# A change to a kernel

A Trainium2 kernel in raw Bass. Each change is traced through the code before it is run; then its result is given, and at the end why.

## The inputs

From the reference program:

~~~python
kernel_name = 'mk_flamingo_gated_d4_seqx_r8_6d53f1'
~~~

The reference program's inputs, by name, type and shape:

~~~text
x: float32 [16, 256, 128]
ctx_1024: float32 [16, 64, 128]
mask_Bx1xSxS2_ik1: int32 [16, 1, 256, 64]
g_xattn: float32 [4]
g_ffn: float32 [4]
L0_xattn_WQ: float32 [16, 128, 64]
L0_xattn_WK: float32 [16, 128, 64]
L0_xattn_WV: float32 [16, 128, 64]
L0_xattn_WO: float32 [1024, 128]
L0_ffn_weight: float32 [128, 128]
L0_ffn_bias: float32 [128]
L0_ffn_delta_w: float32 [128, 4]
L0_ffn_delta_act: float32 [1]
L1_xattn_Wv: float32 [8, 8]
L1_xattn_Wk: float32 [8, 8]
L1_xattn_Wq: float32 [8, 8]
L1_ffn_proj: float32 [128, 16]
L1_ffn_C1: float32 [16, 64]
L1_ffn_Win1: float32 [129, 64]
L1_ffn_Wout1: float32 [512, 64]
L1_ffn_C2: float32 [16, 64]
L1_ffn_Win2: float32 [513, 64]
L1_ffn_Wout2: float32 [128, 64]
L2_xattn_w_sim: float32 [384]
L2_xattn_b_sim: float32 [1]
L2_xattn_W_qv: float32 [512, 128]
L2_xattn_b_qv: float32 [128]
L2_ffn_input_ids: int32 [2, 64]
L2_ffn_gate_w: float32 [16, 128]
L2_ffn_gate_b: float32 [16]
L2_ffn_w13: float32 [16, 128, 128]
L2_ffn_w2: float32 [16, 128, 64]
L2_ffn_w13_s: float32 [128, 128]
L2_ffn_w2_s: float32 [128, 64]
L3_xattn_Wq: float32 [128, 128]
L3_xattn_bq: float32 [128]
L3_xattn_Wk: float32 [128, 128]
L3_xattn_bk: float32 [128]
L3_xattn_Wv: float32 [128, 128]
L3_xattn_bv: float32 [128]
L3_xattn_Wp: float32 [128, 128]
L3_xattn_bp: float32 [128]
L3_ffn_Wg: float32 [128, 8]
L3_ffn_W_in: float32 [8, 128, 512]
L3_ffn_W_out: float32 [8, 256, 128]
~~~

## The kernel

This version passes the check below. Parts that the changes do not touch are left out, as marked.

~~~python
import concourse.bass as bass
from concourse import mybir
from contextlib import ExitStack
class Steps:
    def __init__(self, eng, sem):
        self.eng, self.sem, self.n, self.base = eng, sem, 0, 0
    def __call__(self, ins):
        ins.then_inc(self.sem, 1)
        self.n += 1
        self.eng.wait_ge(self.sem, self.base + self.n)
    def loop(self, start, end, per, body):
        before = self.n
# ... lines 13 to 17 left out
def flamingo_stack(nc, A, out):
    f32, bf16, i32, u32 = mybir.dt.float32, mybir.dt.bfloat16, mybir.dt.int32, mybir.dt.uint32
    ALU, ACT, AX = mybir.AluOpType, mybir.ActivationFunctionType, mybir.AxisListType
    MUL, ADD, SUB, MAX, MIN = ALU.mult, ALU.add, ALU.subtract, ALU.max, ALU.min
    ds = bass.ds
    B, S, D, T = 16, 256, 128, 64
    NT = B * S // 128
    H, HD = 16, D // 16
    TPG = 4
    NG = NT // TPG
    BPG = TPG * 128 // S
    GW = TPG * 128
    HT = H * T
# ... lines 31 to 38 left out
    with ctx:
# ... lines 40 to 48 left out
        mean, rstd = sb("mean", [128, NT]), sb("rstd", [128, NT])
        lnt = sb("lnt", [128, 4, NT])
        ctxT = sb("ctxT", [128, B * T])
        big_a, big_b = sb("big_a", [128, B * HT]), sb("big_b", [128, B * HT])
        att = sb("att", [128, 4 * HT])
        probs = att[:, 0:2 * HT].rearrange("p (j n) -> p j n", j=2)
        probsT = att[:, 2 * HT:4 * HT].rearrange("p (j n) -> p j n", j=2)
        vals = sb("vals", [128, 8, 128])
        xn = sb("xn", [128, 2, TPG, D])
        xnT = sb("xnT", [128, 2, GW])
# ... lines 59 to 64 left out
        ident = sb("ident", [128, 128])
# ... lines 66 to 71 left out
        msplit, msplitT = sb("msplit", [128, 2, 128], bf16), sb("msplitT", [128, S], bf16)
# ... lines 73 to 85 left out
        wq0, wq0T = sb("wq0", [128, D]), sb("wq0T", [128, D])
# ... lines 87 to 89 left out
        psum = ctx.enter_context(nc.psum_tensor("bank", [128, 8 * 512], f32))
        bank = [psum[:, 512 * i:512 * (i + 1)] for i in range(8)]
# ... lines 92 to 99 left out
        g_built, stats_ready = sem("g_built"), sem("stats_ready")
        biased, masked = sem("biased"), sem("masked")
        layer_done = sem("layer_done")
# ... lines 103 to 125 left out
        att_sems, narrow = Att(), Narrow()
        front_sems = Front()
        q_done, q_xT, q_xT_evac, q_o, q_o_read = sem("q_done"), sem("q_xT"), sem("q_xT_evac"), sem("q_o"), sem("q_o_read")
        SHIFTED, HALVED, EARLY = 3, 6, 7
        def turned_to(g, half=1):
            return 2 * g + half + 1 if g < HALVED else HALVED + g + 1
        def readied(g):
            return SHIFTED + g
# ... lines 134 to 173 left out
        def scratch(store, at, parts, *shape):
            n = 1
            for k in shape:
                n *= k
            v = store[0:parts, at:at + n]
            names = " ".join("abcd"[:len(shape)])
            return v.rearrange(f"p ({names}) -> p {names}", **dict(zip("abcd", shape))) if len(shape) > 1 else v
# ... lines 181 to 202 left out
        u2, g2, rb = scratch(big_a, 12288, 128, NG, D), scratch(big_a, 14336, 128, B * T), scratch(big_a, 6144, 96, B * T)
        rb3, w2x = big_a[0:96, 15360:15360 + B * T // 2].bitcast(bf16), scratch(big_a, 15872, 128, 3, 32)
# ... lines 205 to 245 left out
        notmask = big_a[:, B * S:B * S * 3 // 2].bitcast(bf16).rearrange("p (b s) -> p b s", b=B)
        pT = att[:, 0:2 * HT].rearrange("p (i c s) -> p i c s", i=4, c=2)
        qT = vals[:, 4:8, :].rearrange("p (n a) d -> p n (a d)", n=2)
        SETTLED, FIRST_NORMED, FIRST_SIMILAR = NT - TPG, 3 * TPG, 5 * TPG
# ... lines 250 to 255 stand in the diff
        small = scratch(big_a, 4096, 128, 8, NT)
        a4, aT = scratch(big_a, 4352, 128, TPG, 128), scratch(big_a, 4864, 48, GW)
        g1s, g2s, z1s, z2s = (scratch(big_a, 5376 + 512 * k, 128, GW) for k in range(4))
        estats = scratch(big_a, 7424, 128, NT, 6)
# ... lines 260 to 265 left out
        g1, g3 = (store[:, 0:B * HT // 2].rearrange("p (b n) -> p b n", b=B) for store in (big_b, big_a))
        @block.sync
        def _(sp):
            for dst, src in ((wkT, "wkT0"), (wqT, "wqT0")):
                sp.dma_start(dst, A[src]).then_inc(dma_wqk, 16)
            for dst, src in ((wvT, "wvT0"), (wo, "wo0")):
                sp.dma_start(dst, A[src]).then_inc(dma_wvo, 16)
            sp.dma_start(ctxT[:, :], A["ctxT"]).then_inc(dma_ctx, 16)
            sp.dma_start(x[:, 0:TPG, :], A["x"][:, 0:TPG, :]).then_inc(dma_x_first, 16)
            for dst, src in ((head_of, "head_of"), (tg, "gates"), (ident, "ident"), (identb, "identb"), (tri, "tri"),
                             (onesb, "onesb")):
                sp.dma_start(dst[:, :], A[src]).then_inc(dma_const, 16)
# ... lines 278 to 345 left out
        def _(pe):
# ... lines 347 to 369 left out
            def layer1_key(n):
# ... lines 371 to 374 left out
                src = ctxT[:, n * 512:(n + 1) * 512] if n < 2 else keys_mid[n % 2]
# ... lines 376 to 380 left out
            def half_transposes(g, half):
                pe.wait_ge(q_done, 2 * g + 2)
                for j in range(2):
                    mm = nc.tensor.transpose(bank[6][:, j * 128:(j + 1) * 128], xn[:, 1, 2 * half + j], ident[:, :])
                mm.then_inc(q_xT, 1)
            def half_products(g, half):
                pe.wait_ge(q_xT_evac, turned_to(g, half))
                if g or half:
                    pe.wait_ge(q_o_read, turned_to(g, half) - 1)
                for j in range(2):
                    at = (2 * half + j) * 128
                    mm = nc.tensor.matmul(bank[7][:, (1 + j) * 128:(2 + j) * 128], xnT[:, 1, at:at + 128], wq0T[:, :],
                                          start=True, stop=True)
                mm.then_inc(q_o, 1)
            def attention0(s, G):
# ... lines 396 to 423 left out
                def shift(b):
# ... lines 425 to 430 left out
                def values(b):
                    for r in (1, 0):
                        if b and r == 0:
                            pe.wait_ge(s.o_read, 2 * b)
                        for par in range(2):
                            mm = nc.tensor.matmul(bank[4 + r][64 * par:64 * par + 64, :], ctxT[:, b * T:(b + 1) * T],
                                                  wvo[:, par, 4 * r:4 * r + 4], start=True, stop=True)
                        mm.then_inc(s.v, 1)
# ... lines 439 to 475 left out
                for b in range(B):
# ... lines 477 to 485 left out
                    pe.wait_ge(s.normed, 2 * b + 1)
# ... lines 487 to 490 left out
                    if b > 4:
# ... lines 492 to 497 stand in the diff
                    chunk_transposes(1, 0)
# ... lines 499 to 505 left out
                    if b + 1 < B:
# ... lines 507 to 513 stand in the diff
                def to_features(b):
                    pe.wait_ge(s.xn, t0 + b + 1)
                    if b and not wide:
                        pe.wait_ge(s.xT_evac, t0 + b)
# ... lines 518 to 520 left out
                        pe.wait_ge(s.p_read, b - 3)
                    if b == 2 and wide:
# ... lines 523 to 529 stand in the diff
                    dst = bank[7][:, S:2 * S] if b < 2 else bank[6][:, 0:S]
                    nc.tensor.matmul(dst, wblk[:, 1], xnT[:, b % 2, 0:S], start=True, stop=True).then_inc(s.q, 1)
                def natural(b, j):
                    pe.wait_ge(s.q_evac if wide else s.xT_evac, b + 1)
                    if b or j:
                        pe.wait_ge(s.free, 2 * t0 + 2 * b + j)
                    if b and j == 0 and wide:
                        pe.wait_ge(s.nmT_evac, t0 + b)
# ... lines 538 to 549 left out
                def turned(b):
                    if b:
# ... lines 552 to 558 stand in the diff
                            nc.tensor.matmul(bank[i][:, c * S:(c + 1) * S], G[rows_i, b, at:at + 128], feat(b)[rows_i, :],
                                             start=c == 0, stop=False, skip_group_check=True)
# ... lines 561 to 566 left out
                def maxima_transposes(b):
                    pe.wait_ge(s.split, t0 + b + 1)
                    if not wide:
                        pe.wait_ge(s.xT_evac, min(b + 2, B))
                    nmT = (bank[4][:, 0:128] if wide else bank[6][:, S:S + 128]).bitcast(bf16)
                    for j in range(2):
                        mm = nc.tensor.transpose(nmT[:, j * 128:(j + 1) * 128], msplit[:, j], identb[:, :])
                    mm.then_inc(s.nmT, 1)
                def shift(b):
                    pe.wait_ge(s.nmT_evac, t0 + b + 1)
                    for c in range(2):
                        for i in range(4):
                            rows_i = slice(32 * i, 32 * i + 8)
                            mm = nc.tensor.matmul(bank[i][:, c * S:(c + 1) * S], sel[rows_i, c * 128:(c + 1) * 128],
                                                  msplitT[rows_i, :], start=False, stop=True, skip_group_check=True)
                    mm.then_inc(s.shifted, 1)
                def values(b):
                    if wide:
# ... lines 585 to 590 stand in the diff
                    for a in range(2):
                        mm = nc.tensor.matmul(bank[5 if wide else 0][64 * a:64 * a + 64, 0:128], ctxT[:, b * T:(b + 1) * T], wblk[:, 2],
                                              start=True, stop=True)
                    mm.then_inc(s.v, 1)
                def weighted(b):
# ... lines 596 to 601 stand in the diff
                            mm = nc.tensor.matmul(bank[7][32 * i:32 * i + 32, c * S:(c + 1) * S], vz[:, b % 2, 2 * i + c],
                                                  pT[:, i, c], start=True, stop=True)
# ... lines 604 to 642 left out
                        ranks((b - 2) // 2, bank[6][:, 400:472])
                    projection(b)
# ... lines 645 to 659 stand in the diff
                        if b + 2 < B:
                            to_features(b + 2)
                        if b + 1 < B:
                            values(b + 1)
# ... lines 664 to 672 left out
                def layer3():
                    last = NC2 * NG - LAG
# ... lines 675 to 714 left out
                    ranks(NB3 - 1, bank[3][:, 0:72])
# ... lines 716 to 730 stand in the diff
                                     start=k == 0, stop=False)
                nc.tensor.matmul(dst.rearrange("p (a k d) -> p a k d", a=1, k=4), ones[:, :],
# ... lines 733 to 752 stand in the diff
                    for k in range(2):
                        mm = nc.tensor.matmul(bank[4 + k], notmask[halves[k], 0, 0:128], negI[halves[k], :],
                                              start=False, stop=True)
# ... lines 756 to 781 stand in the diff
                    for j in range(TPG):
                        mm = nc.tensor.transpose(bank[0][:, j * 128:(j + 1) * 128], a4[:, j], ident[:, :])
                    mm.then_inc(r_aT, 1)
                def features(g):
                    if g in (0, 1, 2):
                        pe.wait_ge(front_sems.xn, g + 1)
                    else:
                        pe.wait_ge(r_xn, g - 2)
                    if g > 1:
                        pe.wait_ge(front_sems.xT_evac, g - 1)
# ... lines 792 to 794 left out
                    mm.then_inc(front_sems.xT, 1)
                def logits(g):
                    pe.wait_ge(front_sems.xT_evac, g + 1)
# ... lines 798 to 986 left out
            def warm_array(n, at):
                for _ in range(n):
                    nc.tensor.matmul(bank[at][:, :], identb[:, :], negI[:, :], start=True, stop=True)
# ... lines 990 to 1006 left out
                    pe.wait_ge(front_sems.xn, F2S["xn"] + g + 1)
# ... lines 1008 to 1015 left out
                    pe.wait_ge(front_sems.xT_evac, F2S["xT_evac"] + g + 1)
# ... lines 1017 to 1067 left out
            def experts3():
                chunks = CHUNKS3
                def features(q):
# ... lines 1071 to 1076 left out
                    mm.then_inc(m.xT, 1)
                def up(q):
                    ex, i, n = chunks[q]
                    pe.wait_ge(m.xT_evac, T3 + q + 1)
# ... lines 1081 to 1090 left out
                def down(q):
                    ex, i, n = chunks[q]
                    pe.wait_ge(e.act, e3["act"] + 2 * q + 2)
                    if q:
                        pe.wait_ge(e.o_read, e3["o_read"] + q)
# ... lines 1096 to 1106 left out
                    up(q)
                    down(q - 1)
# ... lines 1109 to 1118 stand in the diff
            mumoe(features_s, similarities)
            pe.wait_ge(dma_w[1], 4 * 16)
            pe.wait_ge(dma_blk, 32)
            down2 = experts2(similarity_turns)
            pe.wait_ge(g_built, 2 * B)
# ... lines 1124 to 1129 left out
        def _(act):
            def fold_weights():
                for n in range(0, 8, 2):
                    act.wait_ge(kernel0_mm, n + 1)
                    act.wait_ge(kernel0_evac, n)
                    src = bank[n][:, :]
                    if n < 4:
                        nc.scalar.copy(wqkT[:, 4 * n:4 * n + 4], src.rearrange("p (h d) -> p h d", h=4)).then_inc(kernel0_evac, 1)
# ... lines 1138 to 1156 left out
            def ffn_norms(g):
                act.wait_ge(att_sems.ready, readied(g))
                if g > 1:
                    act.wait_ge(q_done, 2 * g - 2)
                for j in range(TPG):
                    t = TPG * g + j
                    ins = nc.scalar.activation(unrounded[:, g % 2, j], x[:, t], ACT.Identity, bias=lnt[:, 2, t:t + 1],
                                               scale=rstd[:, t:t + 1])
                ins.then_inc(q_normed, 1)
# ... lines 1166 to 1175 left out
            def attention0(s):
# ... lines 1177 to 1186 left out
                def feature_evac(b):
                    act.wait_ge(s.xT, b + 1)
                    nc.scalar.copy(xnT[:, 0, 0:S], bank[6][:, 0:S]).then_inc(s.xT_evac, 1)
# ... lines 1190 to 1192 left out
                def maxima_evac(b):
                    act.wait_ge(s.nmT, b + 1)
                    nc.scalar.copy(msplitT[:, 0:128], bank[6][:, S:S + 64].bitcast(bf16)).then_inc(s.nmT_evac, 1)
# ... lines 1196 to 1229 left out
                for b in range(B):
# ... lines 1231 to 1246 left out
                    turned_evac(b, 0)
# ... lines 1248 to 1253 stand in the diff
                    turned_evac(b, 3)
            def narrow_attention(L, s, scale):
                wide, t0 = L == 3, 0 if L == 1 else B
                def feature_evac(b):
                    act.wait_ge(s.xT, t0 + b + 1)
                    nc.scalar.copy(xnT[:, (b if wide else b + 1) % 2, 0:S],
                                   bank[7 if wide and b < 2 else 6][:, 0:S]).then_inc(s.xT_evac, 1)
                def query_evac(b):
                    act.wait_ge(s.q, b + 1)
                    nc.scalar.activation(qT[:, b % 2], bank[7][:, S:2 * S] if b < 2 else bank[6][:, 0:S], ACT.Identity,
                                         bias=colb[:, COL_BQ:COL_BQ + 1]).then_inc(s.q_evac, 1)
                def maxima_evac(b):
                    act.wait_ge(s.nmT, t0 + b + 1)
                    nmT = bank[4][:, 0:128] if wide else bank[6][:, S:S + 128]
                    nc.scalar.copy(msplitT[:, :], nmT.bitcast(bf16)).then_inc(s.nmT_evac, 1)
# ... lines 1269 to 1273 left out
                def output_evac(b):
                    act.wait_ge(s.o, t0 + b + 1)
                    nc.scalar.copy(oF.rearrange("p c s -> p (c s)"), bank[7]).then_inc(s.o_evac, 1)
# ... lines 1277 to 1291 stand in the diff
                    if b + 2 < B:
                        feature_evac(b + 2)
# ... lines 1294 to 1303 left out
                    nc.scalar.activation(pr, pr, ACT.Exp).then_inc(k3.softmax, 1)
# ... lines 1305 to 1328 stand in the diff
                    nc.scalar.copy(aT, bank[0][0:48, :]).then_inc(r_aT_evac, 1)
                def rank_gates(g, k):
                    act.wait_ge(r_g, g + 1)
                    nc.scalar.copy((g1s, g2s)[k], bank[1 + k][:, :]).then_inc(r_g_evac, 1)
                def feature_evac(g):
                    act.wait_ge(front_sems.xT, g + 1)
                    nc.scalar.copy(xnT_all[:, g * GW:(g + 1) * GW], bank[4 + g % 2 if g < NG - 1 else 7][:, :]) \
                        .then_inc(front_sems.xT_evac, 1)
# ... lines 1337 to 1418 left out
                    act.wait_ge(front_sems.xT, F2S["xT"] + g + 1)
# ... lines 1420 to 1488 left out
            def ln_roots(n):
                nc.scalar.activation(warm[:, n:n + 1], ones[0:1, 0:1], ACT.Sqrt)
                act.wait_ge(ln_var, n - 1)
                nc.scalar.activation(rstd[:, :], lnt[:, 3], ACT.Sqrt).then_inc(ln_root, 1)
# ... lines 1493 to 1495 left out
            attention0(att_sems)
            quantised_ffn()
            narrow_attention(1, narrow, D ** -0.5)
            act.wait_ge(layer_done, 3)
# ... lines 1500 to 1506 left out
        def _(pool):
            step = Steps(pool, pool_step)
            def spread_keys(G):
                with pool.Fori(0, B) as b:
                    nc.gpsimd.tensor_tensor(G[:, ds(b, 1), :].rearrange("p a (h t) -> p (a h) t", h=H // 2),
                                            khat[:, ds(b * T, T)].unsqueeze(1).broadcast_to([128, H // 2, T]),
                                            head8[:, :].unsqueeze(2).broadcast_to([128, H // 2, T]), MUL).then_inc(g_built, 1)
            def attention_norms(n, s):
# ... lines 1515 to 1524 stand in the diff
                    if 2 * b == SETTLED:
# ... lines 1526 to 1529 left out
                    ins.then_inc(s.xn, 1)
                    if n == 2:
                        pool.wait_ge(s.xn, t0 + b + 1)
# ... lines 1533 to 1539 left out
            def similarity_keys():
                step(nc.gpsimd.memset(w2x, 0.0))
                nc.gpsimd.tensor_copy(w2x[:, :, 0:1], colb[:, COL_W2:COL_W2 + 1].unsqueeze(1).broadcast_to([128, 3, 1])) \
# ... lines 1543 to 1554 stand in the diff
                step(tt(spread, ve, vo, ADD))
                step(ts(spread, spread, 1.0 / D, LN_EPS, MUL, ADD))
                step(tt(square, apart, apart, MUL))
                step(ts(square, square, 0.25, None, MUL))
                step(tt(v, spread, square, ADD))
                step(ts(r.bitcast(i32), v.bitcast(i32), -0.5, float(0x5f3759df), MUL, ADD))
                for _ in range(3):
                    step(tt(apart, r, r, MUL))
# ... lines 1563 to 1570 stand in the diff
                nc.gpsimd.tensor_tensor(blocks, blocks, qsc[:, g % 2, 2, :].unsqueeze(2).broadcast_to([128, 16, 32]),
                                        MUL).then_inc(q_done, 1)
# ... lines 1573 to 1580 left out
            def attention0(s):
                for b in range(B):
                    if b > 1 and b % 2 == 0:
                        statistics0(b // 2 - 1)
                    if b == 3:
# ... lines 1586 to 1592 stand in the diff
                        unscaled((b - 3) // 2)
# ... lines 1594 to 1604 stand in the diff
                step(nc.gpsimd.memset(a4, 0.0))
                step(nc.gpsimd.memset(scan0, 1.0))
                nc.gpsimd.memset(scan0[:, :, 0:1], 0.0).then_inc(pool_set, 1)
                pool.wait_ge(stats_ready, 3)
                def norms(g):
                    pool.wait_ge(front_sems.xT, g - 1)
# ... lines 1611 to 1666 left out
                        pool.wait_ge(front_sems.xT, F2S["xT"] + g - 1)
# ... lines 1668 to 1738 left out
        def _(dve):
            step = Steps(dve, dve_step)
            tensor_scalar, tensor_tensor, stt = (nc.vector.tensor_scalar, nc.vector.tensor_tensor,
# ... lines 1742 to 1744 left out
            def fold_weights():
                for n in range(1, 8, 2):
                    dve.wait_ge(kernel0_mm, n + 1)
                    dve.wait_ge(kernel0_evac, n)
                    src = bank[n][:, :]
# ... lines 1750 to 1775 left out
            def moments_of(tiles):
                me, ve, mo, vo = (part(stats[:, :, k], tiles) for k in (1, 2, 4, 5))
                step(tensor_tensor(part(lnt[:, 0], tiles), me, mo, SUB))
                step(tensor_tensor(part(mean, tiles), me, mo, ADD))
                step(tensor_scalar(part(mean, tiles), part(mean, tiles), 0.5, None, MUL))
                step(tensor_tensor(part(lnt[:, 1], tiles), ve, vo, ADD))
                step(stt(part(lnt[:, 2], tiles), part(lnt[:, 0], tiles), 0.25, part(lnt[:, 0], tiles), MUL, MUL))
            def first_root(tiles):
                v, r = part(lnt[:, 3], tiles), part(rstd, tiles)
                step(stt(v, part(lnt[:, 1], tiles), 1.0 / D, part(lnt[:, 2], tiles), MUL, ADD))
                step(tensor_scalar(v, v, LN_EPS, None, ADD))
                step(tensor_scalar(r.bitcast(i32), v.bitcast(i32), -0.5, float(0x5f3759df), MUL, ADD))
            def better_root(tiles):
                v, r, w = part(lnt[:, 3], tiles), part(rstd, tiles), part(lnt[:, 0], tiles)
                step(tensor_tensor(w, r, r, MUL))
                step(stt(w, w, -0.5, v, MUL, MUL))
                step(stt(r, w, 1.5, r, ADD, MUL))
            def norm(dst, t):
                return tensor_scalar(dst, x[:, t], mean[:, ds(t, 1)], rstd[:, ds(t, 1)], SUB, MUL)
            def residual(n, t, o, out_read, count, tiles=1, statistics=True):
                view = x[:, ds(t, tiles), :]
                gate = tg[:, n // 2 + 4 * (n % 2):n // 2 + 4 * (n % 2) + 1]
                stt(view, o.rearrange("p (j d) -> p j d", d=D), gate, view, MUL, ADD).then_inc(out_read, 1)
                dve.wait_ge(out_read, count)
                if statistics:
                    token_statistics(t, tiles)
# ... lines 1802 to 1805 left out
            def block_scales(g):
                dve.wait_ge(q_normed, g + 1)
                amax, scale, inv = (qsc[:, g % 2, k, :] for k in range(3))
                step(nc.vector.tensor_reduce(amax, unrounded[:, g % 2].rearrange("p j (n k) -> p (j n) k", k=32), AX.X, MAX,
                                             apply_absolute_value=True))
                step(tensor_scalar(amax, amax, 1e-30, None, MAX))
                step(tensor_scalar(amax.bitcast(i32), amax.bitcast(i32), 0x7F800000, None, ALU.bitwise_and))
                step(tensor_scalar(scale, amax, 0.25, deltas[:, 4:5], MUL, MUL))
                nc.vector.reciprocal(inv, scale).then_inc(q_rounded, 1)
            def rounded(g):
                src, dst = unrounded[:, g % 2].rearrange("p j d -> p (j d)"), xn[:, 1].rearrange("p j d -> p (j d)")
# ... lines 1817 to 1824 left out
            def half_output(g, half):
                if not half:
                    dve.wait_ge(biased, g + 1)
                dve.wait_ge(q_o, turned_to(g, half))
                residual(1, TPG * g + 2 * half, bank[7][:, 128:384], q_o_read, turned_to(g, half), tiles=2)
# ... lines 1830 to 1862 left out
            def attention0(s):
                def maxima(b):
                    for j in range(2):
                        dve.wait_ge(s.scores, 2 * b + j + 1)
                        ins = nc.vector.tensor_reduce(nmax[:, j], psum[:, 1024 * j:1024 * (j + 1)].rearrange(
                            "p (h t) -> p h t", t=T), AX.X, MAX, negate=True)
                    step(ins)
                def split(b):
                    both = nmax.rearrange("p j (h k) -> p (j h) k", k=8)
                    parts = msplit[:, 0].rearrange("p (n e) -> p n e", e=32)
                    step(nc.vector.tensor_copy(parts[:, :, 0:8], both))
                    tensor_tensor(parts[:, :, 8:16], both, parts[:, :, 0:8], SUB).then_inc(s.nmax, 1)
# ... lines 1875 to 1914 left out
            def narrow_attention(L, s, last_output):
# ... lines 1916 to 1918 left out
                def maxima(b, j):
                    dve.wait_ge(s.nat, 2 * t0 + 2 * b + j + 1)
                    nc.vector.tensor_reduce(nmax[:, j], psum[:, 2048:3072].rearrange("p (h t) -> p h t", t=T),
                                            AX.X, MAX, negate=True).then_inc(s.free, 1)
                def split(b):
                    dve.wait_ge(s.free, 2 * t0 + 2 * b + 2)
                    both = nmax.rearrange("p j (i h) -> p (j i) h", h=4)
                    parts = msplit.rearrange("p j (i e) -> p (j i) e", e=32)
                    step(nc.vector.tensor_copy(parts[:, :, 0:4], both))
                    tensor_tensor(parts[:, :, 4:8], both, parts[:, :, 0:4], SUB).then_inc(s.split, 1)
                def values(b):
# ... lines 1930 to 1943 left out
                def output(b):
                    dve.wait_ge(s.oT, t0 + b + 1)
                    o = bank[7].rearrange("p (k e) -> p k e", e=32)[:, :, 0:18].rearrange("p k (a e) -> p k a e", a=2)
                    sums = rsum.rearrange("p j h -> p (j h)")[:, 0:32].rearrange("p (k a) -> p k a", a=2)
                    step(nc.vector.reciprocal(sums, o[:, :, :, HD]))
                    tensor_tensor(y.rearrange("p j (k a d) -> p (j k) a d", a=2, d=HD), o[:, :, :, 0:HD],
                                  sums.unsqueeze(3).broadcast_to([128, 16, 2, HD]), MUL).then_inc(s.y, 1)
# ... lines 1951 to 1996 left out
                def slots(i):
# ... lines 1998 to 2009 left out
                    step(tensor_scalar(slots3[:, :, tiles], packed[:, :, 0:n], float(NOWHERE), None, ADD))
# ... lines 2011 to 2023 stand in the diff
                            first_root(middle)
                            for _ in range(3):
                                better_root(middle)
                            nc.vector.drain().then_inc(stats_ready, 1)
                        if b == 2:
                            dve.wait_ge(layer_done, 2)
# ... lines 2030 to 2035 left out
                        if b == 4:
                            better_root(rest)
                            better_root(rest)
                            nc.vector.drain().then_inc(stats_ready, 1)
# ... lines 2040 to 2049 left out
                def layer3():
# ... lines 2051 to 2056 left out
                    for b in range(B):
# ... lines 2058 to 2075 left out
                        if b == 0:
                            token_statistics(SETTLED, TPG)
                            nc.vector.drain().then_inc(layer_done, 1)
# ... lines 2079 to 2081 left out
                        if b == 2:
# ... lines 2083 to 2085 left out
                            nc.vector.drain().then_inc(stats_ready, 1)
# ... lines 2087 to 2107 left out
                else:
                    layer1()
            def quantised_ffn():
# ... lines 2111 to 2134 stand in the diff
                    self.count = q + 1
# ... lines 2136 to 2164 left out
                def deltas(self):
                    o, tt, flat = self, tensor_tensor, lambda v: v.rearrange("p t e -> p (t e)")
# ... lines 2167 to 2177 left out
                def thresholds(self):
                    o, sm, reduce, tt = self, self.small, nc.vector.tensor_reduce, tensor_tensor
# ... lines 2180 to 2187 left out
            def mumoe():
# ... lines 2189 to 2202 left out
                def output(g):
                    dve.wait_ge(r_o, g + 1)
                    residual(3, TPG * g, bank[7][:, :], r_o_read, g + 1, tiles=TPG)
# ... lines 2206 to 2255 left out
            def similarity_attention(last_output):
# ... lines 2257 to 2291 left out
                def output(g):
                    dve.wait_ge(m.o, g + 1)
                    tiles = x[:, TPG * g:TPG * g + TPG].rearrange("p (k j) d -> p k j d", k=2)
                    o = psum[:, 2048:3072].rearrange("p (k j d) -> p k j d", k=2, d=D)[:, :, 0:2]
                    stt(tiles, o, tg[:, 2:3], tiles, MUL, ADD).then_inc(m.o_read, 1)
                    dve.wait_ge(m.o_read, g + 1)
# ... lines 2298 to 2348 left out
            def experts2(last_output):
# ... lines 2350 to 2389 left out
                def output(g):
                    dve.wait_ge(e.down, NC2 * (g + 1))
                    residual(5, TPG * g, bank[6][:, :], e.o_read, g + 1, tiles=TPG, statistics=False)
# ... lines 2393 to 2474 left out
            def experts3():
# ... lines 2476 to 2498 left out
                def evacuated(q):
                    ex, i, n = chunks[q]
                    dve.wait_ge(e.o, e3["o"] + q + 1)
                    nc.vector.tensor_copy(xs[:, ex, i:i + n, 0:D], bank[7][:, 0:n * 128].rearrange("p (j d) -> p j d", d=D)
                                          ).then_inc(e.o_read, 1)
# ... lines 2504 to 2524 left out
                                  ).then_inc(k3.added, 1)
# ... lines 2526 to 2532 stand in the diff
            dve.wait_ge(layer_done, 3)
            ln_statistics(2)
            nc.vector.drain().then_inc(stats_ready, 1)
# ... lines 2536 to 2598 left out
~~~

## The check

Each version is built for the chip and then run in the instruction-level simulator with its race detector on. The run must end, and the outputs must be finite and agree with the reference within bounds. A version can fail by a data race, a semaphore race, a deadlock, NaN or inf, wrong values, a read of memory that it has not written, or a refusal by the build. The simulator fills memory that was never written with NaN and refuses most reads of bytes that still belong to an earlier tile. The race detector takes semaphore waits and drains, with what follows from them, as order. Queue order serves between TensorE's matmuls and transposes, except in the row-tile case below; on another engine it does not order a compute instruction's write after an earlier compute instruction's read, whatever the distance. It also counts as data races, when nothing orders them, two engines on one PSUM bank and 32-partition quadrant, reads included; two matmuls from different row tiles of one tiling mode into one bank and quadrant; and two Pool instructions in which different Q7 cores both read or both write the same 16 partitions, the cores being counted from each operand's start partition. A wait on an engine's compute instruction covers its earlier compute instructions. Most reads of SBUF or PSUM bytes last written under another tensor's name are refused, padding included.

## Change 1, to the kernel above

~~~diff
--- before.py
+++ after.py
@@ -250,6 +250,7 @@
         oF = att[:, 2 * HT:2 * HT + 512].rearrange("p (c s) -> p c s", c=2)
         vz = vals[:, 0:4, :].rearrange("p a d -> p (a d)").rearrange("p (n k e) -> p n k e", n=2, k=8)
         unrounded = scratch(big_b, 8192, 128, 2, TPG, D)
+        tokens0 = scratch(att, 3072, 128, GW)
         keys_mid = (xnT[:, 1], xn[:, 1].rearrange("p j d -> p (j d)"))
         KEY_BANKS = tuple(range(8)) + (6, 0, 1, 2, 3, 7, 4, 5) + tuple((7, 4, 5)[n % 3] for n in range(H + 4))
         zs, dz, ztmp, s1, s2, et1, et2, scan0 = (scratch(big_a, 512 * k, 128, NT, E1) for k in range(8))
@@ -492,6 +493,11 @@
                         half_products(*divmod(b - 5, 2))
                     if b + 2 < B:
                         to_features(b + 2)
+                    if b == B - 1:
+                        pe.wait_ge(narrow.xn, 1)
+                        for j in range(2):
+                            mm = nc.tensor.transpose(bank[6][:, j * 128:(j + 1) * 128], xn[:, 0, j], ident[:, :])
+                        mm.then_inc(narrow.xT, 1)
                     pe.wait_ge(s.pT_evac, 4 * b + 1)
                     weighted(0, 0)
                     pe.wait_ge(s.normed, 2 * b + 2)
@@ -507,7 +513,7 @@
                         shift(b + 1)
                     pe.wait_ge(s.pT_evac, 4 * b + 4)
                     weighted(1, 1).then_inc(s.o, 1)
-            def narrow_attention(L, s, G, down2=None):
+            def narrow_attention(L, s, G, down2=None, ffn=None):
                 wide, t0 = L == 3, 0 if L == 1 else B
                 def feat(b):
                     return qT[:, b % 2] if wide else xnT[:, (b + 1) % 2, 0:S]
@@ -523,7 +529,8 @@
                         pe.wait_ge(e.o_read, NG)
                     dst = bank[7 if wide and b < 2 else 6]
                     for j in range(2):
-                        mm = nc.tensor.transpose(dst[:, j * 128:(j + 1) * 128], xn[:, b % 2, j], ident[:, :])
+                        src = y[:, j] if b == 1 and not wide else xn[:, b % 2, j]
+                        mm = nc.tensor.transpose(dst[:, j * 128:(j + 1) * 128], src, ident[:, :])
                     mm.then_inc(s.xT, 1)
                 def queries(b):
                     pe.wait_ge(s.xT_evac, t0 + b + 1)
@@ -552,7 +559,6 @@
                         pe.wait_ge(s.exp, 2 * t0 + 2 * b)
                     if not wide:
                         pe.wait_ge(s.v_evac, b + 1)
-                        pe.wait_ge(q_o_read, turned_to(NG - 1))
                     for c in range(2):
                         for i in range(4):
                             rows_i, at = slice(32 * i, 32 * i + 32), 256 * (i % 2) + 128 * c
@@ -585,6 +591,8 @@
                         pe.wait_ge(s.free, 2 * t0 + 2 * b + 2)
                     elif b:
                         pe.wait_ge(s.exp, 2 * b - 1)
+                    else:
+                        pe.wait_ge(m.u_evac, 2)
                     for j in range(2 if wide else 0):
                         nc.tensor.matmul(bank[5][:, 128 + j * NE3:128 + (j + 1) * NE3], xnT[:, b % 2, j * 128:(j + 1) * 128],
                                          wg3, start=True, stop=True)
@@ -596,6 +604,8 @@
                     pe.wait_ge(s.v_evac, t0 + b + 1)
                     if b:
                         pe.wait_ge(s.y, t0 + b)
+                    elif not wide:
+                        pe.wait_ge(q_o_read, turned_to(NG - 1))
                     pe.wait_ge(s.exp, 2 * t0 + 2 * b + 2)
                     for c in range(2):
                         for i in range(4):
@@ -645,15 +655,21 @@
                 def projected_last():
                     pe.wait_ge(s.yT_evac, B)
                     projection(B - 1)
-                def layer1():
+                def layer1(transposes, products):
                     to_features(1)
+                    natural(0, 1)
+                    transposes(NG - 2)
+                    products(NG - 2)
                     values(0)
-                    natural(0, 1)
                     turned(0)
                     for b in range(B):
                         maxima_transposes(b)
+                        if b == 0:
+                            transposes(NG - 1)
                         if b + 1 < B:
                             natural(b + 1, 0)
+                        if b == 0:
+                            products(NG - 1)
                         shift(b)
                         if b:
                             output_tokens(b - 1)
@@ -716,15 +732,15 @@
                 if wide:
                     layer3()
                 else:
-                    layer1()
+                    layer1(*ffn)
             def similarity_row():
                 pe.wait_ge(dma_w[0], len(early) * 16)
                 pe.wait_ge(m.g2, 1)
                 for n in range(2):
-                    nc.tensor.matmul(bank[3 + n][0:96, :], w2x.rearrange("p k e -> p (k e)"), ctxT[:, n * 512:(n + 1) * 512],
+                    nc.tensor.matmul(bank[2 + n][0:96, :], w2x.rearrange("p k e -> p (k e)"), ctxT[:, n * 512:(n + 1) * 512],
                                      start=True, stop=True).then_inc(m.rb, 1)
             def similarity_values(n):
-                dst = bank[5 + n]
+                dst = bank[n]
                 for k in range(4):
                     g = 4 * n + k
                     nc.tensor.matmul(dst[:, k * 128:(k + 1) * 128], ctxT[:, 2 * g * T:2 * (g + 1) * T], wqv[:, 1],
@@ -733,20 +749,10 @@
                                  rows[:, ROW_QV:ROW_QV + 1, :].unsqueeze(2).broadcast_to([1, 1, 4, D]),
                                  start=False, stop=True).then_inc(m.u, 1)
             def quantised_ffn():
-                half_transposes(HALVED - 1, 1)
-                similarity_row()
-                half_products(HALVED - 1, 1)
-                similarity_values(0)
-                similarity_values(1)
-                def attention_features():
-                    pe.wait_ge(narrow.xn, 1)
-                    for j in range(2):
-                        mm = nc.tensor.transpose(bank[6][:, j * 128:(j + 1) * 128], xn[:, 0, j], ident[:, :])
-                    mm.then_inc(narrow.xT, 1)
                 def attention_scores():
-                    pe.wait_ge(narrow.xT_evac, 1)
                     pe.wait_ge(g_built, B)
                     pe.wait_ge(masked, 8)
+                    pe.wait_ge(att_sems.o_read, 2 * B)
                     halves = [slice(64 * k, 64 * k + 64) for k in range(2)]
                     for k in range(2):
                         nc.tensor.matmul(bank[4 + k], xnT[halves[k], 1, 0:128], g1[halves[k], 0, :], start=True, stop=False)
@@ -756,26 +762,26 @@
                     mm.then_inc(narrow.nat, 1)
                 def transposes(g):
                     pe.wait_ge(q_done, 2 * g + 2)
+                    pe.wait_ge(q_o_read, turned_to(g) - 1)
                     for j in range(TPG):
-                        mm = nc.tensor.transpose(bank[0][:, j * 128:(j + 1) * 128], xn[:, 1, j], ident[:, :])
+                        mm = nc.tensor.transpose(bank[7][:, j * 128:(j + 1) * 128], xn[:, 1, j], ident[:, :])
                     mm.then_inc(q_xT, 1)
                 def products(g):
                     pe.wait_ge(q_xT_evac, turned_to(g))
-                    if g > HALVED:
-                        pe.wait_ge(q_o_read, turned_to(g) - 1)
                     for j in range(TPG):
-                        mm = nc.tensor.matmul(bank[1][:, j * 128:(j + 1) * 128], xnT[:, 0, j * 128:(j + 1) * 128], wq0T[:, :],
+                        mm = nc.tensor.matmul(bank[7][:, j * 128:(j + 1) * 128], tokens0[:, j * 128:(j + 1) * 128], wq0T[:, :],
                                               start=True, stop=True)
                     mm.then_inc(q_o, 1)
-                transposes(NG - 2)
-                pe.wait_ge(m.u_evac, 2)
-                attention_features()
-                products(NG - 2)
+                pe.wait_ge(narrow.xT_evac, 1)
+                half_transposes(HALVED - 1, 1)
                 attention_scores()
-                pe.wait_ge(q_o_read, turned_to(HALVED - 1))
-                warm_array(7, 3)
-                transposes(NG - 1)
-                products(NG - 1)
+                similarity_row()
+                half_products(HALVED - 1, 1)
+                similarity_values(0)
+                similarity_values(1)
+                pe.wait_ge(m.rb_evac, 2)
+                warm_array(3, 2)
+                return transposes, products
             def mumoe(features_s, similarities):
                 def gate_transposes(g):
                     pe.wait_ge(r_a4, g + 1)
@@ -1109,10 +1115,8 @@
                 down(len(chunks) - 1)
             fold_layer0()
             attention0(att_sems, g0)
-            pe.wait_ge(layer_done, 1)
-            quantised_ffn()
-            pe.wait_ge(g_built, B)
-            narrow_attention(1, narrow, g1)
+            ffn0 = quantised_ffn()
+            narrow_attention(1, narrow, g1, ffn=ffn0)
             warm_array(24, 0)
             pe.wait_ge(layer_done, 3)
             features_s, similarities, similarity_turns = similarity_steps()
@@ -1248,6 +1252,9 @@
                     turned_evac(b, 1)
                     if b + 2 < B:
                         feature_evac(b + 2)
+                    if b == B - 1:
+                        act.wait_ge(narrow.xT, 1)
+                        nc.scalar.copy(xnT[:, 1, 0:S], bank[6][:, 0:S]).then_inc(narrow.xT_evac, 1)
                     turned_evac(b, 2)
                     if b + 1 < B:
                         maxima_evac(b + 1)
@@ -1277,15 +1284,13 @@
                 def turned_evac(b):
                     act.wait_ge(s.yT, b + 1)
                     nc.scalar.copy(xnT[:, 1, S:2 * S], bank[6][:, S:2 * S]).then_inc(s.yT_evac, 1)
-                for b in range(2):
-                    if b or wide:
-                        feature_evac(b)
+                for b in range(2 if wide else 0):
+                    feature_evac(b)
                     if b == 0:
                         nc.scalar.activation(warm[:, 1:2], ones[0:1, 0:1], ACT.Exp)
-                    if wide:
-                        query_evac(b)
-                maxima_evac(0)
+                    query_evac(b)
                 if wide:
+                    maxima_evac(0)
                     act.wait_ge(e.down, NC2 * NG)
                 for b in range(B):
                     exponentials(b)
@@ -1305,24 +1310,26 @@
             def similarity_row():
                 for n in range(2):
                     act.wait_ge(m.rb, n + 1)
-                    nc.scalar.activation(rb[:, n * 512:(n + 1) * 512], bank[3 + n][0:96, :], ACT.Identity,
+                    nc.scalar.activation(rb[:, n * 512:(n + 1) * 512], bank[2 + n][0:96, :], ACT.Identity,
                                          bias=colb[0:96, COL_BSIM:COL_BSIM + 1]).then_inc(m.rb_evac, 1)
             def similarity_values(n):
                 act.wait_ge(m.u, n + 1)
-                nc.scalar.copy(u2[:, 4 * n:4 * n + 4], bank[5 + n][:, :].rearrange("p (g d) -> p g d", g=4)) \
+                nc.scalar.copy(u2[:, 4 * n:4 * n + 4], bank[n][:, :].rearrange("p (g d) -> p g d", g=4)) \
                     .then_inc(m.u_evac, 1)
             def quantised_ffn():
                 half_evac(HALVED - 1, 1)
                 similarity_row()
+                ffn_norms(NG - 1)
                 similarity_values(0)
                 similarity_values(1)
-                ffn_norms(NG - 1)
+                act.wait_ge(narrow.xT, 2)
+                nc.scalar.copy(xnT[:, 0, 0:S], bank[6][:, 0:S]).then_inc(narrow.xT_evac, 1)
                 act.wait_ge(q_xT, turned_to(NG - 2))
-                nc.scalar.copy(xnT[:, 0], bank[0][:, :]).then_inc(q_xT_evac, 1)
-                act.wait_ge(narrow.xT, 1)
-                nc.scalar.copy(xnT[:, 1, 0:S], bank[6][:, 0:S]).then_inc(narrow.xT_evac, 1)
+                nc.scalar.copy(tokens0, bank[7][:, :]).then_inc(q_xT_evac, 1)
+                act.wait_ge(narrow.nmT, 1)
+                nc.scalar.copy(msplitT[:, :], bank[6][:, S:S + 128].bitcast(bf16)).then_inc(narrow.nmT_evac, 1)
                 act.wait_ge(q_xT, turned_to(NG - 1))
-                nc.scalar.copy(xnT[:, 0], bank[0][:, :]).then_inc(q_xT_evac, 1)
+                nc.scalar.copy(tokens0, bank[7][:, :]).then_inc(q_xT_evac, 1)
             def mumoe(first_similar):
                 def gate_evac(g):
                     act.wait_ge(r_aT, g + 1)
@@ -1515,10 +1522,10 @@
                 t0 = (n - 1) * B
                 if n == 2:
                     pool.wait_ge(stats_ready, 8)
-                for b in range(1 if n == 1 else 0, B):
+                for b in range(2 if n == 1 else 0, B):
                     if b > 1:
                         pool.wait_ge(s.xT, t0 + b - 1)
-                    elif n == 1:
+                    if n == 1 and b == 3:
                         pool.wait_ge(q_xT, turned_to(NG - 1))
                     if n == 1 and 2 * b == 2 * TPG:
                         pool.wait_ge(stats_ready, 1)
@@ -1543,12 +1550,10 @@
                     .then_inc(m.g2, 1)
                 nc.gpsimd.tensor_scalar(g2, ctxT[:, :], colb[:, COL_W3:COL_W3 + 1], colb[:, COL_W1:COL_W1 + 1],
                                         MUL, ADD).then_inc(m.g2, 1)
-            def statistics0(g):
-                tiles = slice(TPG * g, TPG * g + TPG)
+            def moments_and_roots(tiles):
                 me, ve, mo, vo = (stats[:, tiles, k] for k in (1, 2, 4, 5))
                 apart, spread, square, v = (lnt[:, k, tiles] for k in range(4))
                 mu, r, tt, ts = mean[:, tiles], rstd[:, tiles], nc.gpsimd.tensor_tensor, nc.gpsimd.tensor_scalar
-                pool.wait_ge(att_sems.normed, 4 * g + 5)
                 step(tt(apart, me, mo, SUB))
                 step(tt(mu, me, mo, ADD))
                 step(ts(mu, mu, 0.5, None, MUL))
@@ -1563,8 +1568,18 @@
                     step(tt(apart, apart, v, MUL))
                     step(ts(apart, apart, -0.5, 1.5, MUL, ADD))
                     step(tt(r, r, apart, MUL))
-                step(tt(square, mu, r, MUL))
-                ts(square, square, -1.0, None, MUL).then_inc(att_sems.ready, 1)
+            def statistics0(g):
+                tiles = slice(TPG * g, TPG * g + TPG)
+                shift = lnt[:, 2, tiles]
+                pool.wait_ge(att_sems.normed, 4 * g + 5)
+                moments_and_roots(tiles)
+                step(nc.gpsimd.tensor_tensor(shift, mean[:, tiles], rstd[:, tiles], MUL))
+                nc.gpsimd.tensor_scalar(shift, shift, -1.0, None, MUL).then_inc(att_sems.ready, 1)
+            def norms1(b, dst):
+                for j in range(2):
+                    t = 2 * b + j
+                    ins = nc.gpsimd.tensor_scalar(dst[:, j], x[:, t], mean[:, t:t + 1], rstd[:, t:t + 1], SUB, MUL)
+                ins.then_inc(narrow.xn, 1)
             def unscaled(g):
                 pool.wait_ge(q_rounded, 2 * g + 1)
                 blocks = unrounded[:, g % 2].rearrange("p j (n k) -> p (j n) k", k=32)
@@ -1586,7 +1601,11 @@
                         pool.wait_ge(dma_w[0], len(early) * 16)
                         pool.wait_ge(tables_done, 1)
                         step(nc.gpsimd.tensor_scalar(bias0, bias0, tg[:, 4:5], None, MUL))
+                    if b == B - 3:
+                        moments_and_roots(slice(0, 2 * TPG))
                     if b == B - 1:
+                        pool.wait_ge(s.xT, B)
+                        norms1(0, xn[:, 0])
                         pool.wait_ge(s.scores, 2 * B)
                         similarity_keys()
                     if b > 2 and b % 2:
@@ -1594,11 +1613,8 @@
                     if b > 3 and b % 2 == 0:
                         rescaled(b // 2 - 2)
             def quantised_ffn():
+                norms1(1, y)
                 rescaled(NG - 2)
-                pool.wait_ge(att_sems.ready, readied(NG - 1))
-                for j in range(2):
-                    ins = nc.gpsimd.tensor_scalar(xn[:, 0, j], x[:, j], mean[:, j:j + 1], rstd[:, j:j + 1], SUB, MUL)
-                ins.then_inc(narrow.xn, 1)
                 unscaled(NG - 1)
                 rescaled(NG - 1)
             def mumoe():
@@ -2011,13 +2027,11 @@
                     nc.vector.drain().then_inc(k3.slots, 1)
                 def layer1():
                     middle, rest = slice(2 * TPG, SETTLED), slice(SETTLED, NT)
-                    maxima(0, 0)
-                    last_output(NG - 1)
+                    last_output(maxima, split, values)
                     nc.vector.drain().then_inc(layer_done, 1)
-                    values(0)
-                    maxima(0, 1)
                     for b in range(B):
-                        split(b)
+                        if b:
+                            split(b)
                         if b == 0:
                             moments_of(middle)
                         if b == 1:
@@ -2111,24 +2125,30 @@
                 def output(g):
                     dve.wait_ge(biased, g + 1)
                     dve.wait_ge(q_o, turned_to(g))
-                    residual(1, TPG * g, bank[1][:, :], q_o_read, turned_to(g), tiles=TPG)
-                ends, last = None, slice(NT - 2 * TPG, NT)
-                step(nc.vector.drain())
-                moments_of(ends)
-                first_root(ends)
-                for _ in range(3):
-                    better_root(ends)
-                stt(lnt[:, 2, last], mean[:, last], -1.0, rstd[:, last], MUL, MUL).then_inc(att_sems.ready, 1)
-                rounded(NG - 2)
-                half_output(HALVED - 1, 1)
-                block_scales(NG - 1)
-                step(nc.vector.memset(vals[:, 0:4, :], 0.0))
-                for a in range(2):
-                    ins = nc.vector.memset(vz[64 * a:64 * a + 64, :, :, 9 * a + HD:9 * a + HD + 1], 1.0)
-                step(ins)
-                rounded(NG - 1)
-                output(NG - 2)
-                return output
+                    residual(1, TPG * g, bank[7][:, :], q_o_read, turned_to(g), tiles=TPG)
+                def first_scores(maxima, split, values):
+                    last = slice(SETTLED, NT)
+                    step(nc.vector.drain())
+                    moments_of(last)
+                    first_root(last)
+                    for _ in range(3):
+                        better_root(last)
+                    stt(lnt[:, 2, last], mean[:, last], -1.0, rstd[:, last], MUL, MUL).then_inc(att_sems.ready, 1)
+                    maxima(0, 0)
+                    rounded(NG - 2)
+                    half_output(HALVED - 1, 1)
+                    block_scales(NG - 1)
+                    step(nc.vector.memset(vals[:, 0:4, :], 0.0))
+                    for a in range(2):
+                        ins = nc.vector.memset(vz[64 * a:64 * a + 64, :, :, 9 * a + HD:9 * a + HD + 1], 1.0)
+                    step(ins)
+                    maxima(0, 1)
+                    rounded(NG - 1)
+                    split(0)
+                    values(0)
+                    output(NG - 2)
+                    output(NG - 1)
+                return first_scores
             class Entmax:
                 def __init__(self, q):
                     tiles = slice(q * NT // 4, (q + 1) * NT // 4)
@@ -2526,7 +2546,6 @@
             fold_weights()
             attention0(att_sems)
             nc.vector.drain().then_inc(layer_done, 1)
-            dve.wait_ge(layer_done, 1)
             output0 = quantised_ffn()
             narrow_attention(1, narrow, output0)
             nc.vector.drain().then_inc(layer_done, 1)
~~~

### Trace

**1. Hunks in order.**
- `tokens0` = att columns 3072:3584.
- PE attention0, b = 15: features of narrow batch 0 go to bank 6.
- PE narrow: batch 1 is read from `y`; `turned` loses `q_o_read`, `weighted(0)` gains it; `values(0)` gains `m.u_evac`; `layer1` interleaves FFN groups 6 and 7.
- PE similarity: banks 3,4,5,6 become 2,3,0,1. FFN groups 6 and 7 use bank 7.
- PE main: the `layer_done` and second `g_built` waits go.
- ACT: `narrow.xT_evac` 1 moves into attention0; evacuation 2, the first maxima copy and both `tokens0` copies sit in `quantised_ffn`.
- Pool: roots for tiles 0:8 at b = 13, `norms1(0)` at b = 15, `norms1(1, y)` afterwards; the norm loop starts at 2.
- DVE: `first_scores` covers tiles 28:32, maxima(0,·), split(0), values(0) and outputs 6 and 7.

**2. Constants.** NT = 32, NG = 8, HT = 1024, SETTLED = 28. `turned_to(5,0)` = 11, `turned_to(5)` = 12, `turned_to(6)` = 13, `turned_to(7)` = 14. The twelve halves give q_xT = 12, then 13 and 14. `readied(7)` = 10: Pool's statistics0(0..6) ends at 9, DVE's `stt` gives 10. The counts match.

**3. Pool b = 13.** Are stats of tiles 0:8 final? `moments_and_roots` has no wait of its own. At b = 12 Pool ran `rescaled(4)`, downstream of DVE rounding group 4. PE's half_products(1,1) belongs to b = 8, and (2,0) at b = 9 waits for q_o_read 4. The DVE order of half_output(1,1) and rounding group 4 is left out. The staging puts the former well before. ACT's reads of the old rstd and lnt precede q_normed, hence q_rounded. Each arithmetic op goes through `step`, so `norms1` reads settled values.

**4. Pool b = 15.** `pool.wait_ge(s.xT, B)` says all attention0 feature transposes have read xn[:,0]. `norms1(0, xn[:, 0])` gives narrow.xn = 1. PE needs it after half_products(5,0). Pool's earlier work, rescaled(5), is already required by half_transposes(5,0). No cycle.

**5. Bank 6 at b = 15.** half_transposes(5,0) wrote 0:256. half_products waits q_xT_evac 11, so ACT has read it before the new transposes. ACT's new copy takes the slot `feature_evac(b + 2)` has in other trips, after turned_evac(b,1) and before turned_evac(b,2), and PE's block takes the slot of to_features. It overwrites xnT[:,1,0:256], last read by half_products(5,0), which precedes narrow.xT on PE. half_evac(5,1) writes the separate columns 256:512.

**6. PE quantised_ffn.** narrow.xT_evac 1 is waited before half_transposes(5,1) refills bank 6. With `layer_done` gone, could DVE still read attention output in a bank now written? `values` waits `s.o_read, 2 * b` only before bank 4, which points to the output there; attention_scores waits `att_sems.o_read, 2 * B` before banks 4 and 5. Banks 0 to 3 follow the last `s.pT_evac, 4 * b + 4`. The exact output bank is in left-out lines.

**7. Could `g_built` or `masked` deadlock?** PE now needs g_built 16 before the scores on which DVE's maxima(0,0) waits, ahead of rounded(6). Pool's rescaled(6) depends on that. The call site of spread_keys(g1) and the producer of masked are left out; no printed line puts either after Pool's quantised_ffn. No finding.

**8. Similarity.** Row matmuls go to banks 2 and 3, values to 0 and 1. ACT consumes rb, runs ffn_norms(7) (ready 10 comes from DVE before any score is needed), then u. The warm matmuls in bank 2 wait rb_evac 2. values(0) in bank 0 waits m.u_evac 2; that also frees bank 1 for `turned`. ACT's rb evacuations free bank 3.

**9. First narrow trip.** to_features(1): xn 2 and xT_evac 1; bank 6 was released by half_products(5,1). natural(0,1): free 1 from maxima(0,0). transposes(6): q_done 14 and q_o_read 12, both from DVE work that needs only nat 1. ACT waits narrow.xT 2, copies bank 6, then takes q_xT 13 into tokens0. products(6) waits q_xT_evac 13 and reuses bank 7.

**10. DVE beside it.** maxima(0,1) needs nat 2; rounded(7), split(0), values(0), then output(6) with q_o 13. PE's turned(0) waits v_evac 1, met without output(6). maxima_transposes(0) waits split 1 and xT_evac 2, so ACT is off bank 6. transposes(7) waits q_o_read 13; ACT takes nmT 1, then q_xT 14. This matches PE's order. products(7) follows evacuation 14, and output(7) gives 14, on which weighted(0) waits before bank 7. All engines advance.

**11. tokens0.** Its bytes lie in attention0's probsT, whose reads precede q_xT 13 on PE. The second copy waits q_xT 14, after products(6). pT ends at 2048 and oF at 2560: no overlap.

**12. `y`.** Pool writes it after scores 2B and q_rounded 13, but not after PE's last weighted of attention0. If y were a view of att this would race. Its declaration is left out, and every printed use is in the narrow layers. DVE's first later write waits oT 1, behind to_features(1). Open, not shown faulty.

**13. Norm loop.** b = 2 writes xn[:,0] after xT 1. b = 3 writes xn[:,1] after xT 2 and q_xT 14, past transposes(7). b = 4 waits stats_ready 1. Tiles 8:28 and 28:32 are still computed by DVE after outputs 6 and 7. The loop skips split(0) and keeps the other trips.

**14. DVE same-engine hazards.** `step(nc.vector.drain())` replaces the layer_done wait before lnt and nmax are rewritten. split waits free 2. The later rewrite of tiles 28:32 follows many step waits. layer_done still reaches 1, 2, 3.

**15. Weighing.** No printed line yields a failure. The riskiest new access is FFN group 7 sharing bank 7 with narrow attention; `pe.wait_ge(q_o_read, turned_to(g) - 1)` and the wait of 14 in weighted close it. The remaining risk is in unseen lines: the storage of `y`, the placement of g_built and masked, and the exact DVE order in attention0. The forecast is a pass.

Verdict before the run: it passes the check (chance of passing: 70 in 100).

### Result

The version passed the check. It also gave the right result on a Trainium2 chip.

## Why change 1 passed

A near version failed with a data race:

~~~text
PsumBankConflict: PSUM bank conflict (core 0): PE WRITE(bank) and the earlier Activation READ(bank) both use PSUM bank 2, partitions 0-31, and nothing orders them: the earlier instruction is Activation instruction #320 and engine PE is only synchronized with Activation instructions through #319.
Prior Instruction I-6255 : ACT Activation wait:S[m_rb]>=1 out=[dt.float32@big_a_set+6144:[[16384, 96], [1, 512]]] in=[dt.float32@bank_set+1024:[[4096, 96], [1, 512]], dt.float32@colb_set+7:[[8, 96], [1, 1]], 1, 0] func=ActivationFunctionType.Identity  update:S[m_rb_evac]++1
[cut]
~~~

From that version to this one:

~~~diff
--- before.py
+++ after.py
@@ -780,4 +780,5 @@
                 similarity_values(0)
                 similarity_values(1)
+                pe.wait_ge(m.rb_evac, 2)
                 warm_array(3, 2)
                 return transposes, products
@@ -2125,5 +2126,5 @@
                     dve.wait_ge(biased, g + 1)
                     dve.wait_ge(q_o, turned_to(g))
-                    residual(1, TPG * g, bank[1][:, :], q_o_read, turned_to(g), tiles=TPG)
+                    residual(1, TPG * g, bank[7][:, :], q_o_read, turned_to(g), tiles=TPG)
                 def first_scores(maxima, split, values):
                     last = slice(SETTLED, NT)
~~~

The easiest place to break is bank 2 in PE's `quantised_ffn`. `similarity_row` now writes banks 2 and 3, ACT reads them into `rb`, and `warm_array(3, 2)` then overwrites bank 2 with three matmuls. After `similarity_row`, `half_products(HALVED - 1, 1)` waits for `q_xT_evac` 12, which only reaches ACT's `half_evac`, issued before the `rb` copies. The two `similarity_values` calls wait for nothing. The wait `pe.wait_ge(m.rb_evac, 2)` closes this, since each of ACT's two copies increments once.

The near version lacks that wait. The other differing line, which moves DVE's read of FFN groups 6 and 7 from bank 1 to bank 7 where `products` writes, repairs a separate fault that the message does not report. The message names ACT #320, the activation with `wait:S[m_rb]>=1` reading bank 2, and says PE is synchronized only through #319. The PE instruction is cut from the message; it is likely the first warm matmul.

The rule comes from the check and the message: two engines on one PSUM bank and quadrant need an order. The Trainium skill's PSUM page agrees that the hardware does not arbitrate such accesses and raises `PSUM_COLLISION`, with wrong data possible for the reader. The near version on a chip: not run.

The kernel before the change read `rb` from banks 3 and 4, and warmed bank 3 only after `pe.wait_ge(q_o_read, turned_to(HALVED - 1))` and `pe.wait_ge(m.u_evac, 2)`; ACT issued the u copies after the `rb` copies, so the latter wait covered them.

The trace in hindsight. The forecast was right. Step 8 decided the exposed place: "The warm matmuls in bank 2 wait rb_evac 2". Step 15 ranked bank 7 as riskiest instead; its two waits, for 12 and 13 in `transposes` and 14 in `weighted(0)`, recount correctly. Two details are inexact without changing the forecast: step 9 credits `q_done` 14 to DVE work, but Pool's last block multiplication increments it, downstream of DVE's rounding; and step 14 says that the drain replaces the `layer_done` wait, but `step(nc.vector.drain())` already stood in the old `quantised_ffn`. Steps 3, 6, 7 and 12 rested partly on left-out lines. The run settles for the simulator that `g_built` and `masked` do not deadlock, and that the storage of `y`, the first eight tiles' statistics and the dropped `layer_done` wait raise no reported race. The chip run separately showed a right result.

To carry over. When results move to other PSUM banks and a filler matmul targets one of them, check that a wait that covers the last reader's completion stands before the filler. An earlier wait on the same engine, such as `q_xT_evac` here, does not cover later reads.
